# A change to a kernel

A Trainium2 kernel in raw Bass. Each change is traced through the code before it is run; then its result is given, and at the end why.

## The inputs

From the reference program:

~~~python
kernel_name = 'mk_xattn_ffn_d1_seqx_r4_74d694'
~~~

The reference program's inputs, by name, type and shape:

~~~text
x: float32 [16, 256, 256]
ctx_1024: float32 [16, 256, 256]
L0_xattn_Wq: float32 [256, 256]
L0_xattn_bq: float32 [256]
L0_xattn_Wk: float32 [256, 256]
L0_xattn_bk: float32 [256]
L0_xattn_Wv: float32 [256, 256]
L0_xattn_bv: float32 [256]
L0_xattn_Wo: float32 [256, 256]
L0_xattn_bo: float32 [256]
L0_ffn_ln1_w: float32 [256]
L0_ffn_ln2_w: float32 [256]
L0_ffn_wqkv: float32 [384, 256]
L0_ffn_wo: float32 [256, 256]
L0_ffn_gate_w: float32 [8, 256]
L0_ffn_w13: float32 [8, 1024, 256]
L0_ffn_w2: float32 [8, 256, 512]
~~~

## The kernel

This version passes the check below. Parts that the changes do not touch are left out, as marked.

~~~python
from contextlib import ExitStack
import concourse.bass as bass
import numpy as np
from concourse import mybir
F32 = mybir.dt.float32
F32R = mybir.dt.float32r
I32 = mybir.dt.int32
U32 = mybir.dt.uint32
ALU = mybir.AluOpType
ACT = mybir.ActivationFunctionType
AX = mybir.AxisListType
P = 128
D = 256
DC = D // P
S = 256
TC = S // P
B = 16
PAIRS = B // 2
NH = 16
HD = D // NH
NKV = 4
# ... lines 22 to 26 left out
NT = B * TC
# ... lines 28 to 31 left out
class Sems:
# ... lines 33 to 38 left out
    def some(self, name, n):
        return [self.one(f"{name}{s}") for s in range(n)]
    def two(self, name):
        return self.some(name, 2)
# ... lines 43 to 64 left out
def project_first(nc, dram, const):
    with ExitStack() as ctx:
        def sb(name, shape, dt=F32):
            return ctx.enter_context(nc.sbuf_tensor(f"p1_{name}", shape, dt))
        sems = Sems(nc, ctx, "p1")
# ... lines 70 to 74 left out
        st = [sb(f"st{s}", [P, TC, 6]) for s in range(2)]
        mv = [sb(f"mv{s}", [P, TC, 2]) for s in range(2)]
# ... lines 77 to 86 left out
        pP = {n: [banks.take([P, 2, 256]) for s in range(2)] for n in "qkv"}
        w_in = sems.one("w_in")
        x_in, c_in = sems.two("x_in"), sems.two("c_in")
        stats, moments, eps_added, rstd = (sems.two(n) for n in ("stats", "moments", "eps_added", "rstd"))
        normed = sems.two("normed")
        turned_x, turned_c = sems.two("turned_x"), sems.two("turned_c")
        xT_out, cT_out = sems.two("xT_out"), sems.two("cT_out")
        proj = {n: sems.two(f"proj_{n}") for n in "qkv"}
        hi_out = {n: sems.two(f"hi_{n}") for n in "qk"}
        lo_out = {n: sems.two(f"lo_{n}") for n in "qk"}
        v_out = sems.two("v_out")
        qk_stored, v_stored = sems.two("qk_stored"), sems.two("v_stored")
        W_DMAS = 6 * 16
        with nc.Block() as block:
            @block.sync
            def _(sp):
                def load(i, s):
                    sp.dma_start(x[s][:], dram["x"][2 * i + s].rearrange("(t p) d -> p t d", p=P)).then_inc(x_in[s], 16)
                    sp.dma_start(c[s][:], dram["ctx"][2 * i + s].rearrange("(t p) d -> p t d", p=P)).then_inc(c_in[s], 16)
                def store(i, s):
                    b = 2 * i + s
                    for n in "qk":
                        sp.wait_ge(hi_out[n][s], DC * (i + 1))
                        sp.wait_ge(lo_out[n][s], DC * (i + 1))
                        for part, tile in (("h", hi), ("l", lo)):
                            sp.dma_start(dram[f"q1{n}{part}"][b].rearrange("(c p) t -> p c t", p=P),
                                         tile[n][s][:].bitcast(F32)).then_inc(qk_stored[s], 16)
                    sp.wait_ge(v_out[s], i + 1)
                    sp.dma_start(dram["q1v"][b].rearrange("(t p) n -> p t n", p=P),
                                 v[s][:].rearrange("p t h e -> p t (h e)")).then_inc(v_stored[s], 16)
                load(0, 0)
# ... lines 118 to 123 left out
                load(0, 1)
                with sp.Fori(0, PAIRS - 1) as i:
                    for s in range(2):
                        sp.wait_ge(normed[s], TC * (i + 1))
                        sp.wait_ge(turned_c[s], i + 1)
                        load(i + 1, s)
                    for s in range(2):
                        store(i, s)
                for s in range(2):
                    store(PAIRS - 1, s)
                for s in range(2):
                    sp.wait_ge(qk_stored[s], 4 * 16 * PAIRS)
                    sp.wait_ge(v_stored[s], 16 * PAIRS)
            @block.gpsimd
            def _(pool):
                with pool.Fori(0, PAIRS) as i:
                    for s in range(2):
                        pool.wait_ge(moments[s], TC * (i + 1))
                        nc.gpsimd.tensor_tensor(ve[s][:], mv[s][:, :, 1], const["eps"][:, 0:TC], ALU.add).then_inc(eps_added[s], 1)
# ... lines 143 to 145 left out
            def _(dve):
                with dve.Fori(0, PAIRS) as i:
                    for s in range(2):
                        dve.wait_ge(x_in[s], 16 * (i + 1))
                        for t in range(TC):
                            nc.vector.bn_stats(st[s][:, t, :], x[s][:, t, :]).then_inc(stats[s], 1)
                        dve.wait_ge(stats[s], TC * (i + 1))
                        carry(dve, const)
                        for t in range(TC):
                            nc.vector.bn_aggr(mv[s][:, t, :], st[s][:, t, :]).then_inc(moments[s], 1)
                    for s in range(2):
                        dve.wait_ge(rstd[s], i + 1)
                        dve.wait_ge(turned_x[s], i)
                        for t in range(TC):
                            nc.vector.tensor_scalar(xn[s][:, t, :], x[s][:, t, :], mv[s][:, t, 0:1], rs[s][:, t:t + 1],
# ... lines 161 to 165 left out
                    for s in range(2):
# ... lines 167 to 175 left out
                        nc.vector.tensor_tensor(
                            v[s][:], pP["v"][s][:].rearrange("p t (h e) -> p t h e", h=NH),
                            bv[:].rearrange("p (u h e) -> p u h e", u=1, h=NH).to_broadcast([P, TC, NH, HD]),
                            ALU.add).then_inc(v_out[s], 1)
            @block.scalar
            def _(act):
                act.wait_ge(w_in, W_DMAS)
                with act.Fori(0, PAIRS) as i:
# ... lines 184 to 195 left out
            def _(pe):
                pe.wait_ge(w_in, W_DMAS)
                with pe.Fori(0, PAIRS) as i:
# ... lines 199 to 211 left out
                    for s in range(2):
                        pe.wait_ge(cT_out[s], i + 1)
                        for n, w, src in (("k", wk, cT), ("v", None, cT), ("q", wq, xT)):
                            if n == "q":
                                pe.wait_ge(xT_out[s], i + 1)
                            if n == "v":
                                pe.wait_ge(v_out[s], i)
# ... lines 219 to 230 left out
def attention(nc, dram, const, tag, kv_heads, causal):
    SLOTS = 4
    LOOPS = B // SLOTS - 1
# ... lines 234 to 243 left out
    with ExitStack() as ctx:
        def sb(name, shape, dt=F32):
            return ctx.enter_context(nc.sbuf_tensor(f"{tag}_{name}", shape, dt))
        banks = Banks(const)
        phase_sems = Sems(nc, ctx, tag)
        sems = phase_sems.some
        qs = [sb(f"qs{u}", [P, HP, S], F32R) for u in range(SLOTS)]
        ks = [sb(f"ks{u}", [P, KG, S], F32R) for u in range(SLOTS)]
        vc = [sb(f"vc{u}", [P, TC, kv_heads, HD]) for u in range(SLOTS)]
        v = [sb(f"v{u}", [P, TC, kv_heads, VW]) for u in range(SLOTS)]
        mx = [sb(f"mx{r}", [P, NB1, P]) for r in range(2)]
        nmh = [sb(f"nmh{u}", [NH, S], F32R) for u in range(SLOTS)]
        nml = [sb(f"nml{u}", [NH, S], F32R) for u in range(SLOTS)]
# ... lines 257 to 264 left out
        qk_in, v_in, v_padded = sems("qk_in", SLOTS), sems("v_in", SLOTS), sems("v_padded", SLOTS)
        s1_ready, s1_used = sems("s1_ready", 2), sems("s1_used", 2)
        max_done = sems("max_done", 1)[0]
        nmh_done, relayed = sems("nmh_done", SLOTS), sems("relayed", SLOTS)
# ... lines 269 to 275 left out
        def items(u):
            found = []
            for p in range(HP):
                if p == 1 and u + 1 < B:
                    found.append((p, "turn", u + 1))
                if u + 2 < B:
# ... lines 282 to 288 left out
        LAST = [(0, "sums", (B - 1, 1))]
        STEP = len(items(1))
        assert SLOTS * STEP % 2 == 0
        def numbered(i, u):
            n = len(FIRST) + sum(len(items(k)) for k in range(u))
            return [(p, what, x, (n + k) % 2, SLOTS * STEP // 2 * i + (n + k) // 2) for k, (p, what, x) in enumerate(items(u))]
        def first_items():
            return [(p, what, x, k % 2, k // 2) for k, (p, what, x) in enumerate(FIRST)]
        def last_items():
            n = len(FIRST) + sum(len(items(k)) for k in range(B))
            return [(0, what, x, (n + k) % 2, (n + k) // 2) for k, (_, what, x) in enumerate(LAST)]
        def steps(eng, step):
            step(0, 0)
            with eng.Fori(0, LOOPS) as i:
                for u in range(1, SLOTS + 1):
                    step(i, u)
            for u in range(SLOTS * LOOPS + 1, B):
                step(0, u)
        with nc.Block() as block:
            @block.sync
            def _(sp):
                def load(i, u):
                    b, k = SLOTS * i + u, u % SLOTS
                    for par in range(2):
                        r0 = 64 * par
                        for row, part in ((0, "h"), (HD, "l"), (2 * HD, "h")):
                            src = dram[f"{tag}q{part}"][b].rearrange("(j e r) t -> e r j t", e=2, r=HD)[par]
                            sp.dma_start(qs[k][r0 + row:r0 + row + HD, :, :].bitcast(F32), src).then_inc(qk_in[k], 16)
                        for row, part in ((0, "h"), (HD, "h"), (2 * HD, "l")):
                            if kv_heads == NH:
                                src = dram[f"{tag}k{part}"][b].rearrange("(j e r) t -> e r j t", e=2, r=HD)[par]
                            else:
                                src = dram[f"{tag}k{part}"][b].rearrange("(j r) t -> r j t", r=HD)
                            sp.dma_start(ks[k][r0 + row:r0 + row + HD, :, :].bitcast(F32), src).then_inc(qk_in[k], 16)
                    sp.dma_start(vc[k][:].rearrange("p t h e -> p t (h e)"),
                                 dram[f"{tag}v"][b].rearrange("(t p) n -> p t n", p=P)).then_inc(v_in[k], 16)
                def relay(u, q, m):
                    sp.wait_ge(s1_used[q], m + 1)
                    for par in range(2):
                        for k, part in enumerate((nmh, nml)):
                            row = 64 * par + 3 * HD + k
                            sp.dma_start(qs[u % SLOTS][row:row + 1, :, :].bitcast(F32),
                                         part[u % SLOTS][par * HP:(par + 1) * HP, :].bitcast(F32)).then_inc(relayed[u % SLOTS], 16)
                def store(i, u):
                    b = SLOTS * i + u
                    for h in range(2):
                        sp.wait_ge(o_out[h], b + 1)
                    carry(sp, const)
                    sp.dma_start(dram[f"{tag}o"][b].rearrange("(t p) d -> p t d", p=P),
                                 o[u % 2][:].rearrange("p t h e -> p t (h e)")).then_inc(o_stored[u % 2], 16)
# ... lines 339 to 342 left out
                def step(i, u):
                    if u + 3 < B:
                        sp.wait_ge(w_used[QUADS - 1], SLOTS * i + u)
                        carry(sp, const)
                        load(i, u + 3)
                    relays(numbered(i, u))
                    if u > 0:
                        store(i, u - 1)
                sp.wait_ge(k_ones, 4)
                for u in range(3):
                    load(0, u)
                relays(first_items())
                steps(sp, step)
                store(0, B - 1)
                for r in range(2):
                    sp.wait_ge(o_stored[r], 16 * B // 2)
            @block.gpsimd
            def _(pool):
                for u in range(SLOTS):
# ... lines 362 to 364 left out
                def pad(i, u):
                    k = u % SLOTS
                    pool.wait_ge(v_in[k], 16 * (i + u // SLOTS + 1))
                    carry(pool, const)
                    nc.gpsimd.tensor_copy(v[k][:, :, :, 0:HD], vc[k][:]).then_inc(v_padded[k], 1)
                def step(i, u):
                    if u + 2 < B:
                        pad(i, u + 2)
                    if causal:
                        for p in range(HP):
                            n = HP * u + p
                            pool.wait_ge(exp_done[n % 2], HP * SLOTS // 2 * i + n // 2 + 1)
# ... lines 377 to 387 left out
            def _(dve):
# ... lines 389 to 396 left out
                def negate(i, u, q, m):
                    k, g = u % SLOTS, i + u // SLOTS
# ... lines 399 to 404 left out
                def normalise(i, u, h, q, m):
                    b = SLOTS * i + u
# ... lines 407 to 410 left out
                    dve.wait_ge(o_stored[u % 2], 16 * ((SLOTS // 2) * i + u // 2))
# ... lines 412 to 424 left out
                for u in range(SLOTS):
# ... lines 426 to 436 left out
            def _(act):
                def exponentials(i, u, p):
                    n, g = HP * u + p, p // 2
                    q = n % 2
                    act.wait_ge(s2_ready[q], HP * SLOTS // 2 * i + n // 2 + 1)
                    act.wait_ge(w_used[g], SLOTS * i + u)
                    nc.scalar.activation(w[g][:, 2 * (p % 2):2 * (p % 2) + 2, :], ps2[q][:, :, 0:W2], ACT.Exp,
                                         scale=SCALE).then_inc(exp_done[q], 1)
                def sums_out(i, u, h):
                    b = SLOTS * i + u
# ... lines 447 to 457 left out
                sums_out(0, B - 1, 1)
            @block.tensor
            def _(pe):
                def scores_for_max(u, h, q):
                    k = u % SLOTS
# ... lines 463 to 473 left out
                def scores(i, u, h):
                    n = HP * u + h // 2
                    q, k = n % 2, u % SLOTS
                    r0, j = 64 * (h % 2), h // 2
                    if h == 0:
                        pe.wait_ge(relayed[k], RELAY_DMAS * (i + u // SLOTS + 1))
                    if h % 2 == 0:
                        pe.wait_ge(exp_done[q], HP * SLOTS // 2 * i + n // 2)
# ... lines 482 to 488 left out
                def weigh(i, u, g):
                    b, h, k = SLOTS * i + u, g // 2, u % SLOTS
                    for p in (2 * g, 2 * g + 1):
                        n = HP * u + p
                        pe.wait_ge(exp_done[n % 2], HP * SLOTS // 2 * i + n // 2 + 1)
                    if causal:
                        pe.wait_ge(masked[g], b + 1)
                    if g == 0:
                        pe.wait_ge(v_padded[k], i + u // SLOTS + 1)
# ... lines 498 to 507 left out
                def handle(i, found, p):
                    for at, what, x, q, m in found:
                        if at != p:
                            continue
                        if what == "score" and x[1] == 0:
                            pe.wait_ge(qk_in[x[0] % SLOTS], QK_DMAS * (i + x[0] // SLOTS + 1))
                        if what == "turn" and causal:
                            pe.wait_ge(max_done, SLOTS * i + x + 1)
                        if what == "turn" and not causal and x in (0, B - 1):
                            pe.wait_ge(s1_used[1 - q], m + q)
                        if what == "sums":
                            pe.wait_ge(oT_out[x[1]], SLOTS * i + x[0] + 1)
# ... lines 520 to 527 left out
                                for g in range(2):
                                    at0 = (2 * t + g) * P
                                    mm = nc.tensor.transpose(ps1[q][:, at0:at0 + P], oT[x[1]][:, g, t * P:(t + 1) * P], const["ident"][:])
                        mm.then_inc(s1_ready[q], 1)
                        yield
                def step(i, u):
                    found = numbered(i, u)
                    for p in range(HP):
                        beside = handle(i, found, p)
                        next(beside, None)
                        scores(i, u, 2 * p)
                        next(beside, None)
                        scores(i, u, 2 * p + 1)
                        for _ in beside:
                            pass
                        if p == 0 and u > 0:
                            weigh(i, u - 1, QUADS - 1)
                        if p in (2, 4, 6):
                            weigh(i, u, p // 2 - 1)
                for _ in handle(0, first_items(), 0):
                    pass
                steps(pe, step)
                weigh(0, B - 1, QUADS - 1)
                for _ in handle(0, last_items(), 0):
                    pass
        phase_sems.clear()
# ... lines 554 to 559 stand in the diff
        banks = Banks(const)
        sems = Sems(nc, ctx, "p3")
        wo = sb("wo", [P, DC, D])
        wqkv = sb("wqkv", [P, DC, QKV])
# ... lines 564 to 592 stand in the diff
        with nc.Block() as block:
# ... lines 594 to 604 stand in the diff
                        sp.dma_start(dram[n][b].rearrange("(t p) d -> p t d", p=P), tile[s][:]).then_inc(x1z_stored[s], 16)
                    for n, tile, ready in (("q2qh", qh, qh_out), ("q2ql", ql, ql_out)):
                        sp.wait_ge(ready[s], i + 1)
                        sp.dma_start(dram[n][b].rearrange("(c p) t -> p c t", p=P), tile[s][:].bitcast(F32)).then_inc(stored[s], 16)
                    for n, tile, ready in (("q2kh", kh, kh_out), ("q2kl", kl, kl_out)):
                        sp.wait_ge(ready[s], i + 1)
                        carry(sp, const)
                        sp.dma_start(dram[n][b], tile[s][:].bitcast(F32)).then_inc(stored[s], 16)
                    sp.dma_start(dram["q2v"][b].rearrange("(t p) n -> p t n", p=P),
                                 qkv[s][:, :, ROPED * HD:QKV]).then_inc(stored[s], 16)
                load(0, 0)
                for tile, n in ((wo, "wo1"), (wqkv, "wqkv")):
                    sp.dma_start(tile[:], dram[n].rearrange("(c p) o -> p c o", p=P)).then_inc(w_in, 16)
                for tile, n in ((cos, "cos"), (sin, "sin")):
                    sp.dma_start(tile[:], dram[n].rearrange("(t p) e -> p t e", p=P)).then_inc(w_in, 16)
# ... lines 620 to 648 stand in the diff
                        chain = [(sc[s][:, 0, :], var, eps, ALU.add), (sc[s][:, 1, :], sc[s][:, 0, :], half, ALU.pow),
                                 (sc[s][:, 2, :], var, sc[s][:, 1, :], ALU.mult), (sc[s][:, 3, :], sc[s][:, 2, :], sc[s][:, 1, :], ALU.mult),
                                 (sc[s][:, 4, :], sc[s][:, 3, :], eps, ALU.add), (sc[s][:, 5, :], sc[s][:, 4, :], half, ALU.pow)]
                        for k, (out, in0, in1, op) in enumerate(chain):
# ... lines 653 to 659 stand in the diff
                                                ALU.add).then_inc(roped[s], 1)
# ... lines 661 to 668 stand in the diff
                        nc.vector.tensor_tensor(x1[s][:], po[:], xb[s][:], ALU.add).then_inc(x1_out[s], 1)
                        dve.wait_ge(x1_out[s], i + 1)
                        for t in range(TC):
                            nc.vector.bn_stats(st[s][:, t, :], x1[s][:, t, :]).then_inc(stats[s], 1)
                        dve.wait_ge(stats[s], TC * (i + 1))
# ... lines 674 to 680 stand in the diff
                                                          ALU.subtract, ALU.mult)
                        ins.then_inc(z_out[s], 1)
                        dve.wait_ge(z_out[s], i + 1)
                        dve.wait_ge(h_turned[s], i)
                        for t in range(TC):
# ... lines 686 to 692 stand in the diff
                            heads = pp[t][:, 0:ROPED * HD].rearrange("p (h e) -> p h e", e=HD)
                            def table(tile, e0, e1):
                                return tile[:, t:t + 1, e0:e1].to_broadcast([P, ROPED, e1 - e0])
                            nc.vector.tensor_tensor(qc[s][:, t, :, :], heads, table(cos, 0, HD), ALU.mult).then_inc(roped_c[s], 1)
# ... lines 697 to 703 stand in the diff
                        dve.wait_ge(kh_out[s], i + 1)
# ... lines 705 to 726 stand in the diff
                        nc.scalar.copy(kh[s][:], pk[0:NKV * HD, :]).then_inc(kh_out[s], 1)
            @block.tensor
            def _(pe):
                pe.wait_ge(w_in, W_DMAS)
                def turn(out, src):
                    for c in range(DC):
# ... lines 733 to 768 stand in the diff
                                mm = nc.tensor.transpose(out, qkv[s][:, t, c * P:(c + 1) * P], const["ident"][:])
                        mm.then_inc(qk_turned[s], 1)
        sems.clear()
def finish_attention(nc, dram, const):
    with ExitStack() as ctx:
        def sb(name, shape, dt=F32):
            return ctx.enter_context(nc.sbuf_tensor(f"p5_{name}", shape, dt))
        banks = Banks(const)
        sems = Sems(nc, ctx, "p5")
        wo = sb("wo", [P, DC, D])
        gate = sb("gate", [P, DC, E])
        ln2 = sb("ln2", [P, D])
        a = [sb(f"a{s}", [P, TC, D]) for s in range(2)]
        x1 = [sb(f"x1{s}", [P, TC, D]) for s in range(2)]
        z = [sb(f"z{s}", [P, TC, D]) for s in range(2)]
        aT = [sb(f"aT{s}", [P, DC, S]) for s in range(2)]
        z2 = [sb(f"z2{s}", [P, TC, D]) for s in range(2)]
        r = [sb(f"r{s}", [P, TC, D]) for s in range(2)]
        sq = [sb(f"sq{s}", [P, TC, D]) for s in range(2)]
        ms = [sb(f"ms{s}", [P, TC]) for s in range(2)]
        sc = [sb(f"sc{s}", [P, 3, TC]) for s in range(2)]
        h = [sb(f"h{s}", [P, TC, D]) for s in range(2)]
        hT = [sb(f"hT{s}", [P, DC, S]) for s in range(2)]
        pa = [banks.take([P, DC, S]) for s in range(2)]
        po = [banks.take([P, TC, D]) for s in range(2)]
        ph = [banks.take([P, DC, S]) for s in range(2)]
        pl = [banks.take([P, TC, E]) for s in range(2)]
        w_in = sems.one("w_in")
        (a_in, xz_in, a_turned, aT_out, wo_done, z2_out, r_out, squared, scaled, h_out, h_turned, hT_out, logits_done,
         logits_out, r_stored, h_stored) = (
            sems.two(n) for n in ("a_in", "xz_in", "a_turned", "aT_out", "wo_done", "z2_out", "r_out", "squared", "scaled",
                                  "h_out", "h_turned", "hT_out", "logits_done", "logits_out", "r_stored", "h_stored"))
        W_DMAS = 3 * 16
        with nc.Block() as block:
            @block.sync
            def _(sp):
                def load(i, s):
                    b = 2 * i + s
                    sp.dma_start(a[s][:], dram["q2o"][b].rearrange("(t p) d -> p t d", p=P)).then_inc(a_in[s], 16)
                    sp.dma_start(z[s][:], dram["z"][b].rearrange("(t p) d -> p t d", p=P)).then_inc(xz_in[s], 16)
                    sp.dma_start(x1[s][:], dram["x1"][b].rearrange("(t p) d -> p t d", p=P)).then_inc(xz_in[s], 16)
                def store(i, s):
                    b = 2 * i + s
                    for n, tile, ready, done in (("r", r, r_out, r_stored), ("h2", h, h_out, h_stored)):
                        sp.wait_ge(ready[s], i + 1)
                        carry(sp, const)
                        sp.dma_start(dram[n][b].rearrange("(t p) d -> p t d", p=P), tile[s][:]).then_inc(done[s], 16)
                load(0, 0)
# ... lines 817 to 819 left out
                load(0, 1)
                with sp.Fori(0, PAIRS - 1) as i:
                    for s in range(2):
                        sp.wait_ge(a_turned[s], i + 1)
                        sp.wait_ge(r_out[s], i + 1)
                        carry(sp, const)
                        load(i + 1, s)
                    for s in range(2):
                        store(i, s)
                for s in range(2):
                    store(PAIRS - 1, s)
                for s in range(2):
                    sp.wait_ge(r_stored[s], 16 * PAIRS)
                    sp.wait_ge(h_stored[s], 16 * PAIRS)
            @block.gpsimd
            def _(pool):
                with pool.Fori(0, PAIRS) as i:
                    for s in range(2):
# ... lines 838 to 840 left out
                        nc.gpsimd.tensor_tensor(r[s][:], x1[s][:], z2[s][:], ALU.add).then_inc(r_out[s], 1)
                    for s in range(2):
                        pool.wait_ge(squared[s], TC * (i + 1))
                        chain = [(sc[s][:, 0, :], ms[s][:], const["inv_d"][:, 0:TC], ALU.mult),
                                 (sc[s][:, 1, :], sc[s][:, 0, :], const["eps"][:, 0:TC], ALU.add),
                                 (sc[s][:, 2, :], sc[s][:, 1, :], const["neg_half"][:, 0:TC], ALU.pow)]
# ... lines 847 to 851 left out
            def _(dve):
                dve.wait_ge(w_in, W_DMAS)
                with dve.Fori(0, PAIRS) as i:
                    for s in range(2):
                        dve.wait_ge(wo_done[s], i + 1)
# ... lines 857 to 859 left out
                    for s in range(2):
                        dve.wait_ge(scaled[s], 3 * (i + 1))
                        dve.wait_ge(h_stored[s], 16 * i)
                        for t in range(TC):
                            ins = nc.vector.scalar_tensor_tensor(h[s][:, t, :], z2[s][:, t, :], sc[s][:, 2, t:t + 1], ln2[:],
# ... lines 865 to 870 left out
            def _(act):
                with act.Fori(0, PAIRS) as i:
                    for s in range(2):
                        act.wait_ge(a_turned[s], i + 1)
                        act.wait_ge(wo_done[s], i)
                        nc.scalar.copy(aT[s][:], pa[s][:]).then_inc(aT_out[s], 1)
# ... lines 877 to 881 left out
                    for s in range(2):
                        act.wait_ge(h_turned[s], i + 1)
                        act.wait_ge(logits_done[s], i)
                        nc.scalar.copy(hT[s][:], ph[s][:]).then_inc(hT_out[s], 1)
            @block.tensor
            def _(pe):
# ... lines 888 to 893 left out
                with pe.Fori(0, PAIRS) as i:
                    for s in range(2):
                        pe.wait_ge(a_in[s], 16 * (i + 1))
                        pe.wait_ge(aT_out[s], i)
                        turn(pa[s], a[s]).then_inc(a_turned[s], 1)
                    for s in range(2):
                        pe.wait_ge(aT_out[s], i + 1)
                        pe.wait_ge(z2_out[s], i)
                        for t in range(TC):
                            for c in range(DC):
                                mm = nc.tensor.matmul(po[s][:, t, :], aT[s][:, c, t * P:(t + 1) * P], wo[:, c, :],
                                                      start=(c == 0), stop=(c == DC - 1))
                        mm.then_inc(wo_done[s], 1)
                    for s in range(2):
                        pe.wait_ge(h_out[s], i + 1)
                        pe.wait_ge(hT_out[s], i)
                        turn(ph[s], h[s]).then_inc(h_turned[s], 1)
                    for s in range(2):
                        pe.wait_ge(hT_out[s], i + 1)
                        pe.wait_ge(logits_out[s], i)
                        for t in range(TC):
                            for c in range(DC):
                                mm = nc.tensor.matmul(pl[s][:, t, :], hT[s][:, c, t * P:(t + 1) * P], gate[:, c, :],
# ... lines 917 to 919 left out
def route(nc, dram, const):
    with ExitStack() as ctx:
        def sb(name, shape, dt=F32):
            return ctx.enter_context(nc.sbuf_tensor(f"p6_{name}", shape, dt))
# ... lines 924 to 935 left out
        sems = Sems(nc, ctx, "p6")
# ... lines 937 to 945 left out
        with nc.Block() as block:
# ... lines 947 to 1004 left out
            def _(pe):
                pe.wait_ge(masks, 1)
                flat = m[:].rearrange("p t e -> p (t e)")
                nc.tensor.matmul(pc[:].rearrange("p t e -> p (t e)"), const["before"][:], flat, start=True, stop=True)
                nc.tensor.matmul(pt[:].rearrange("p t e -> p (t e)"), const["ones"][:], flat, start=True, stop=True).then_inc(counted, 1)
        sems.clear()
def dispatch(nc, dram, const):
    RING = 4
    with ExitStack() as ctx:
        h = [ctx.enter_context(nc.sbuf_tensor(f"p7_h{k}", [P, D], F32)) for k in range(RING)]
        sems = Sems(nc, ctx, "p7")
        h_in, sent = (sems.some(n, RING) for n in ("h_in", "sent"))
# ... lines 1017 to 1035 left out
def experts(nc, dram, const):
    LOOPS = (TILES - 2) // 2
    with ExitStack() as ctx:
        def sb(name, shape, dt=F32):
            return ctx.enter_context(nc.sbuf_tensor(f"p8_{name}", shape, dt))
        banks = Banks(const)
        sems = Sems(nc, ctx, "p8")
# ... lines 1043 to 1050 left out
        py = [banks.take([P, D]) for s in range(2)]
        (x_in, x_turned, xT_out, gate_done, up_done, silu_out, g_out, g_turned, gT_out, down_done, y_out, y_stored) = (
            sems.two(n) for n in ("x_in", "x_turned", "xT_out", "gate_done", "up_done", "silu_out", "g_out", "g_turned", "gT_out",
# ... lines 1054 to 1056 left out
        def steps(eng, step):
            step(0, 0)
            with eng.Fori(0, LOOPS) as i:
# ... lines 1060 to 1062 left out
        with nc.Block() as block:
            @block.sync
            def _(sp):
                def load(i, u):
                    sp.dma_start(x[u % 2][:], xs[2 * i + u]).then_inc(x_in[u % 2], 16)
                def store(i, u):
                    sp.wait_ge(y_out[u % 2], i + u // 2 + 1)
                    carry(sp, const)
                    sp.dma_start(ys[2 * i + u], y[u % 2][:]).then_inc(y_stored[u % 2], 16)
                def step(i, u):
                    if u + 2 < TILES and not (u == 2 and False):
                        sp.wait_ge(x_turned[u % 2], i + u // 2 + 1)
                        carry(sp, const)
                        load(i, u + 2)
                    if u > 0:
                        store(i, u - 1)
                load(0, 0)
                load(0, 1)
                step(0, 0)
                with sp.Fori(0, LOOPS - 1) as i:
# ... lines 1083 to 1086 left out
                store(0, TILES - 1)
# ... lines 1088 to 1131 left out
            def _(pe):
                def turn_x(i, u):
                    s, n = u % 2, i + u // 2
                    pe.wait_ge(x_in[s], 16 * (n + 1))
# ... lines 1136 to 1183 left out
def combine(nc, dram, const):
    RING = 4
    with ExitStack() as ctx:
        def sb(name):
            return [ctx.enter_context(nc.sbuf_tensor(f"p9_{name}{k}", [P, D], F32)) for k in range(RING)]
        sems = Sems(nc, ctx, "p9")
        r, y1, y2, t1, t2 = (sb(n) for n in ("r", "y1", "y2", "t1", "t2"))
        r_in, y_in, half, summed, stored = (sems.some(n, RING) for n in ("r_in", "y_in", "half", "summed", "stored"))
        rt = dram["r"].rearrange("b (t p) d -> (b t) p d", p=P)
        out = dram["out"].rearrange("b (t p) d -> (b t) p d", p=P)
        with nc.Block() as block:
            @block.sync
            def _(sp):
                for t in range(NT + 2):
# ... lines 1198 to 1202 left out
                    if t >= 2:
                        k, n = (t - 2) % RING, (t - 2) // RING
                        sp.wait_ge(summed[k], n + 1)
                        sp.dma_start(out[t - 2], t2[k][:]).then_inc(stored[k], 16)
                for k in range(RING):
                    sp.wait_ge(stored[k], 16 * (NT // RING))
# ... lines 1209 to 1219 left out
            def _(dve):
                for t in range(NT):
# ... lines 1222 to 1227 left out
                    if n:
                        dve.wait_ge(stored[k], 16 * n)
                    nc.vector.scalar_tensor_tensor(t2[k][:], y2[k][:], const["weight"][:, 1, t:t + 1], t1[k][:],
                                                   ALU.mult, ALU.add).then_inc(summed[k], 1)
def build(nc, dram):
    with ExitStack() as ctx:
        def internal(name, shape):
            dram[name] = nc.dram_tensor(name, shape, F32, kind="Internal").ap()
        for n in ("q1qh", "q1ql", "q1kh", "q1kl", "q2qh", "q2ql"):
            internal(n, [B, D, S])
        for n in ("q1v", "q1o", "q2o", "x1", "z", "r", "h2"):
            internal(n, [B, S, D])
        for n in ("q2kh", "q2kl"):
            internal(n, [B, NKV * HD, S])
        internal("q2v", [B, S, NKV * HD])
        internal("xs", [TILES * P, D])
        internal("ys", [TILES * P, D])
        const = {"carried": ctx.enter_context(nc.semaphore("carried")),
                 "w_experts_in": ctx.enter_context(nc.semaphore("w_experts_in"))}
        shapes = {"ident": [P, P], "ones": [P, P], "before": [P, P], "neg_half": [P, TC], "eps": [P, TC], "inv_d": [P, TC],
# ... lines 1248 to 1258 left out
        with nc.Block() as block:
            @block.gpsimd
            def _(pool):
                g = nc.gpsimd
                n = 0
                for name, value in (("neg_half", -0.5), ("eps", EPS), ("inv_d", 1.0 / D), ("ident", 0.0), ("ones", 1.0), ("before", 1.0),
                                    ("mask", 0.0), ("zero", 0.0)):
                    g.memset(const[name][:], value).then_inc(filled, 1)
                    n += 1
                pool.wait_ge(filled, n)
                g.affine_select(out=const["ident"][:], in_=const["ident"][:], compare_op=ALU.not_equal, fill=1.0, base=0,
                                pattern=[[-1, P]], channel_multiplier=1).then_inc(filled, 1)
                g.affine_select(out=const["before"][:], in_=const["before"][:], compare_op=ALU.is_gt, fill=0.0, base=0,
                                pattern=[[1, P]], channel_multiplier=-1).then_inc(filled, 1)
                g.affine_select(out=const["mask"][:], in_=const["mask"][:], compare_op=ALU.is_ge, fill=NEG, base=0,
                                pattern=[[-1, P]], channel_multiplier=1).then_inc(filled, 1)
                g.iota(const["iota_e"][:], pattern=[[1, E]], base=0, channel_multiplier=0, allow_small_or_imprecise_dtypes=True).then_inc(filled, 1)
                g.iota(const["iota_less"][:], pattern=[[1, E]], base=-E, channel_multiplier=0, allow_small_or_imprecise_dtypes=True).then_inc(filled, 1)
                g.iota(const["iota_j"][:], pattern=[[1, TILES]], base=0, channel_multiplier=0, allow_small_or_imprecise_dtypes=True).then_inc(filled, 1)
            @block.vector
            def _(dve):
                dve.wait_ge(filled, 14)
                nc.vector.tensor_copy(const["ident_r"][:], const["ident"][:]).then_inc(filled, 1)
                nc.vector.memset(const["mask_r"][:, 0:P].bitcast(F32), 0.0).then_inc(filled, 1)
                for c in (1, 2):
                    nc.vector.tensor_copy(const["mask_r"][:, c * P:(c + 1) * P], const["mask"][:]).then_inc(filled, 1)
            @block.scalar
            def _(act):
                act.wait_ge(filled, 14)
                act.dma_start(dram["xs"].rearrange("(j p) d -> p j d", p=P),
# ... lines 1289 to 1297 stand in the diff
                for e in range(E):
                    act.dma_start(const["w13"][:, e], dram["w13"][e].rearrange("(c p) o -> p c o", p=P)).then_inc(const["w_experts_in"], 16)
                    act.dma_start(const["w2"][:, e], dram["w2"][e].rearrange("(c p) o -> p c o", p=P)).then_inc(const["w_experts_in"], 16)
                act.wait_ge(xs_zeroed, 16)
        attention(nc, dram, const, "q2", NKV, True)
        finish_attention(nc, dram, const)
        route(nc, dram, const)
        dispatch(nc, dram, const)
        experts(nc, dram, const)
        combine(nc, dram, const)
def kernel(**inputs):
    import numpy as _np
    import concourse.bacc as _bacc
    from concourse import mybir as _mybir
    from concourse.bass_utils import run_bass_kernel_spmd as _run
    nc = _bacc.Bacc("TRN2", target_bir_lowering=False, num_devices=1)
    def as_is(name):
        return _np.ascontiguousarray(inputs[name])
    def turned(name):
        return _np.ascontiguousarray(_np.swapaxes(_np.asarray(inputs[name]), -1, -2))
    inv_freq = _np.float32(1.0) / _np.float32(10000.0) ** (_np.arange(0, HD, 2, dtype=_np.float32) / _np.float32(HD))
    angle = _np.arange(S, dtype=_np.float32)[:, None] * inv_freq[None, :]
    cos = _np.concatenate([_np.cos(angle), _np.cos(angle)], axis=-1)
    sin = _np.concatenate([-_np.sin(angle), _np.sin(angle)], axis=-1)
    data = {"x": as_is("x"), "ctx": as_is("ctx_1024"),
            "wq1": turned("L0_xattn_Wq"), "bq": as_is("L0_xattn_bq"), "wk1": turned("L0_xattn_Wk"), "bk": as_is("L0_xattn_bk"),
# ... lines 1324 to 1327 left out
    dram = {n: nc.dram_tensor(f"in_{n}", a.shape, _mybir.dt.from_np(a.dtype), kind="ExternalInput").ap() for n, a in data.items()}
    dram["out"] = nc.dram_tensor("out_0", (B, S, D), F32, kind="ExternalOutput").ap()
# ... lines 1330 to 1332 left out
~~~

## The check

Each version is built for the chip and then run in the instruction-level simulator with its race detector on. The run must end, and the outputs must be finite and agree with the reference within bounds. A version can fail by a data race, a semaphore race, a deadlock, NaN or inf, wrong values, a read of memory that it has not written, or a refusal by the build. The simulator fills memory that was never written with NaN and refuses most reads of bytes that still belong to an earlier tile. The race detector takes semaphore waits and drains, with what follows from them, as order. Queue order serves between TensorE's matmuls and transposes, except in the row-tile case below; on another engine it does not order a compute instruction's write after an earlier compute instruction's read, whatever the distance. It also counts as data races, when nothing orders them, two engines on one PSUM bank and 32-partition quadrant, reads included; two matmuls from different row tiles of one tiling mode into one bank and quadrant; and two Pool instructions in which different Q7 cores both read or both write the same 16 partitions, the cores being counted from each operand's start partition. A wait on an engine's compute instruction covers its earlier compute instructions. Most reads of SBUF or PSUM bytes last written under another tensor's name are refused, padding included.

## Change 1, to the kernel above

~~~diff
--- before.py
+++ after.py
@@ -554,6 +554,10 @@
 def middle(nc, dram, const):
     QKV = (NH + 2 * NKV) * HD
     ROPED = NH + NKV
+    SLOTS = 4
+    TURNS = B // SLOTS
+    def before(s):
+        return (s - 1) % SLOTS
     with ExitStack() as ctx:
         def sb(name, shape, dt=F32):
             return ctx.enter_context(nc.sbuf_tensor(f"p3_{name}", shape, dt))
@@ -564,29 +568,29 @@
         bo = sb("bo", [P, D])
         ln1 = sb("ln1", [P, D])
         cos, sin = sb("cos", [P, TC, HD]), sb("sin", [P, TC, HD])
-        a = [sb(f"a{s}", [P, TC, D]) for s in range(2)]
-        x = [sb(f"x{s}", [P, TC, D]) for s in range(2)]
-        xb = [sb(f"xb{s}", [P, TC, D]) for s in range(2)]
-        aT = [sb(f"aT{s}", [P, DC, S]) for s in range(2)]
-        x1 = [sb(f"x1{s}", [P, TC, D]) for s in range(2)]
-        st = [sb(f"st{s}", [P, TC, 6]) for s in range(2)]
-        mv = [sb(f"mv{s}", [P, TC, 2]) for s in range(2)]
-        sc = [sb(f"sc{s}", [P, 6, TC]) for s in range(2)]
-        z = [sb(f"z{s}", [P, TC, D]) for s in range(2)]
-        h = [sb(f"h{s}", [P, TC, D]) for s in range(2)]
-        hT = [sb(f"hT{s}", [P, DC, S]) for s in range(2)]
-        qc = [sb(f"qc{s}", [P, TC, ROPED, HD]) for s in range(2)]
-        qr = [sb(f"qr{s}", [P, TC, ROPED, HD]) for s in range(2)]
-        qkv = [sb(f"qkv{s}", [P, TC, QKV]) for s in range(2)]
-        qh, ql = ([sb(f"{n}{s}", [P, DC, S], F32R) for s in range(2)] for n in ("qh", "ql"))
-        kh, kl = ([sb(f"{n}{s}", [NKV * HD, S], F32R) for s in range(2)] for n in ("kh", "kl"))
+        a = [sb(f"a{s}", [P, TC, D]) for s in range(SLOTS)]
+        x = [sb(f"x{s}", [P, TC, D]) for s in range(SLOTS)]
+        xb = [sb(f"xb{s}", [P, TC, D]) for s in range(SLOTS)]
+        aT = [sb(f"aT{s}", [P, DC, S]) for s in range(SLOTS)]
+        x1 = [sb(f"x1{s}", [P, TC, D]) for s in range(SLOTS)]
+        st = [sb(f"st{s}", [P, TC, 6]) for s in range(SLOTS)]
+        mv = [sb(f"mv{s}", [P, TC, 2]) for s in range(SLOTS)]
+        sc = [sb(f"sc{s}", [P, 6, TC]) for s in range(SLOTS)]
+        z = [sb(f"z{s}", [P, TC, D]) for s in range(SLOTS)]
+        h = [sb(f"h{s}", [P, TC, D]) for s in range(SLOTS)]
+        hT = [sb(f"hT{s}", [P, DC, S]) for s in range(SLOTS)]
+        qc = [sb(f"qc{s}", [P, TC, ROPED, HD]) for s in range(SLOTS)]
+        qr = [sb(f"qr{s}", [P, TC, ROPED, HD]) for s in range(SLOTS)]
+        qkv = [sb(f"qkv{s}", [P, TC, QKV]) for s in range(SLOTS)]
+        qh, ql = ([sb(f"{n}{s}", [P, DC, S], F32R) for s in range(SLOTS)] for n in ("qh", "ql"))
+        kh, kl = ([sb(f"{n}{s}", [NKV * HD, S], F32R) for s in range(SLOTS)] for n in ("kh", "kl"))
         pa, po, ph = banks.take([P, DC, S]), banks.take([P, TC, D]), banks.take([P, DC, S])
         pp = [banks.take([P, 2 * S])[:, 0:QKV] for t in range(TC)]
         pq, pk = banks.take([P, DC, S]), banks.take([P, 2 * S])[:, 0:S]
         w_in = sems.one("w_in")
         (a_in, x_in, biased, a_turned, aT_out, wo_done, x1_out, stats, moments, scaled, z_out, h_out, h_turned, hT_out,
          qkv_done, v_out, roped_c, roped, qk_turned, qh_out, kh_out, ql_out, kl_out, stored, x1z_stored) = (
-            sems.two(n) for n in ("a_in", "x_in", "biased", "a_turned", "aT_out", "wo_done", "x1_out", "stats", "moments",
+            sems.some(n, SLOTS) for n in ("a_in", "x_in", "biased", "a_turned", "aT_out", "wo_done", "x1_out", "stats", "moments",
                                   "scaled", "z_out", "h_out", "h_turned", "hT_out", "qkv_done", "v_out", "roped_c", "roped",
                                   "qk_turned", "qh_out", "kh_out", "ql_out", "kl_out", "stored", "x1z_stored"))
         W_DMAS = 6 * 16
@@ -594,11 +598,11 @@
             @block.sync
             def _(sp):
                 def load(i, s):
-                    b = 2 * i + s
+                    b = SLOTS * i + s
                     sp.dma_start(a[s][:], dram["q1o"][b].rearrange("(t p) d -> p t d", p=P)).then_inc(a_in[s], 16)
                     sp.dma_start(x[s][:], dram["x"][b].rearrange("(t p) d -> p t d", p=P)).then_inc(x_in[s], 16)
                 def store(i, s):
-                    b = 2 * i + s
+                    b = SLOTS * i + s
                     for n, tile, ready in (("x1", x1, x1_out), ("z", z, z_out)):
                         sp.wait_ge(ready[s], i + 1)
                         carry(sp, const)
@@ -620,29 +624,29 @@
                 for tile, n in ((bo, "bo"), (ln1, "ln1")):
                     sp.dma_start(tile[:], dram[n].partition_broadcast(P)).then_inc(w_in, 16)
                 load(0, 1)
-                with sp.Fori(0, PAIRS - 1) as i:
-                    for s in range(2):
+                with sp.Fori(0, TURNS - 1) as i:
+                    for s in range(SLOTS):
                         sp.wait_ge(a_turned[s], i + 1)
                         sp.wait_ge(biased[s], i + 1)
                         carry(sp, const)
                         load(i + 1, s)
-                    for s in range(2):
+                    for s in range(SLOTS):
                         store(i, s)
-                for s in range(2):
-                    store(PAIRS - 1, s)
-                for s in range(2):
-                    sp.wait_ge(x1z_stored[s], 2 * 16 * PAIRS)
-                    sp.wait_ge(stored[s], 5 * 16 * PAIRS)
+                for s in range(SLOTS):
+                    store(TURNS - 1, s)
+                for s in range(SLOTS):
+                    sp.wait_ge(x1z_stored[s], 2 * 16 * TURNS)
+                    sp.wait_ge(stored[s], 5 * 16 * TURNS)
             @block.gpsimd
             def _(pool):
                 pool.wait_ge(w_in, W_DMAS)
-                with pool.Fori(0, PAIRS) as i:
-                    for s in range(2):
+                with pool.Fori(0, TURNS) as i:
+                    for s in range(SLOTS):
                         pool.wait_ge(x_in[s], 16 * (i + 1))
                         pool.wait_ge(x1_out[s], i)
                         nc.gpsimd.tensor_tensor(xb[s][:], x[s][:], bo[:].rearrange("p (t d) -> p t d", t=1).to_broadcast([P, TC, D]),
                                                 ALU.add).then_inc(biased[s], 1)
-                    for s in range(2):
+                    for s in range(SLOTS):
                         var = mv[s][:, :, 1]
                         eps, half = const["eps"][:, 0:TC], const["neg_half"][:, 0:TC]
                         pool.wait_ge(moments[s], TC * (i + 1))
@@ -653,7 +657,7 @@
                             if k:
                                 pool.wait_ge(scaled[s], len(chain) * i + k)
                             nc.gpsimd.tensor_tensor(out, in0, in1, op).then_inc(scaled[s], 1)
-                    for s in range(2):
+                    for s in range(SLOTS):
                         pool.wait_ge(roped_c[s], 3 * TC * (i + 1))
                         pool.wait_ge(stored[s], 5 * 16 * i)
                         nc.gpsimd.tensor_tensor(qkv[s][:, :, 0:ROPED * HD].rearrange("p t (h e) -> p t h e", e=HD), qc[s][:], qr[s][:],
@@ -661,8 +665,8 @@
             @block.vector
             def _(dve):
                 dve.wait_ge(w_in, W_DMAS)
-                with dve.Fori(0, PAIRS) as i:
-                    for s in range(2):
+                with dve.Fori(0, TURNS) as i:
+                    for s in range(SLOTS):
                         dve.wait_ge(wo_done[s], i + 1)
                         dve.wait_ge(biased[s], i + 1)
                         dve.wait_ge(x1z_stored[s], 2 * 16 * i)
@@ -674,7 +678,7 @@
                         carry(dve, const)
                         for t in range(TC):
                             nc.vector.bn_aggr(mv[s][:, t, :], st[s][:, t, :]).then_inc(moments[s], 1)
-                    for s in range(2):
+                    for s in range(SLOTS):
                         dve.wait_ge(scaled[s], 6 * (i + 1))
                         for t in range(TC):
                             ins = nc.vector.tensor_scalar(z[s][:, t, :], x1[s][:, t, :], mv[s][:, t, 0:1], sc[s][:, 1, t:t + 1],
@@ -686,7 +690,7 @@
                             ins = nc.vector.scalar_tensor_tensor(h[s][:, t, :], z[s][:, t, :], sc[s][:, 5, t:t + 1], ln1[:],
                                                                  ALU.mult, ALU.mult)
                         ins.then_inc(h_out[s], 1)
-                    for s in range(2):
+                    for s in range(SLOTS):
                         dve.wait_ge(qkv_done[s], i + 1)
                         dve.wait_ge(roped[s], i)
                         for t in range(TC):
@@ -697,7 +701,7 @@
                             H2 = HD // 2
                             nc.vector.tensor_tensor(qr[s][:, t, :, 0:H2], heads[:, :, H2:HD], table(sin, 0, H2), ALU.mult).then_inc(roped_c[s], 1)
                             nc.vector.tensor_tensor(qr[s][:, t, :, H2:HD], heads[:, :, 0:H2], table(sin, H2, HD), ALU.mult).then_inc(roped_c[s], 1)
-                    for s in range(2):
+                    for s in range(SLOTS):
                         dve.wait_ge(qh_out[s], i + 1)
                         dve.wait_ge(stored[s], 5 * 16 * i)
                         nc.vector.tensor_tensor(ql[s][:], pq[:], qh[s][:].bitcast(F32), ALU.subtract).then_inc(ql_out[s], 1)
@@ -705,22 +709,22 @@
                         nc.vector.tensor_tensor(kl[s][:], pk[0:NKV * HD, :], kh[s][:].bitcast(F32), ALU.subtract).then_inc(kl_out[s], 1)
             @block.scalar
             def _(act):
-                with act.Fori(0, PAIRS) as i:
-                    for s in range(2):
+                with act.Fori(0, TURNS) as i:
+                    for s in range(SLOTS):
                         act.wait_ge(a_turned[s], i + 1)
                         act.wait_ge(wo_done[s], i)
                         nc.scalar.copy(aT[s][:], pa[:]).then_inc(aT_out[s], 1)
-                    for s in range(2):
+                    for s in range(SLOTS):
                         act.wait_ge(h_turned[s], i + 1)
                         act.wait_ge(qkv_done[s], i)
                         nc.scalar.copy(hT[s][:], ph[:]).then_inc(hT_out[s], 1)
-                    for s in range(2):
+                    for s in range(SLOTS):
                         act.wait_ge(qkv_done[s], i + 1)
                         act.wait_ge(roped_c[s], 3 * TC * (i + 1))
                         act.wait_ge(stored[s], 5 * 16 * i)
                         for t in range(TC):
                             nc.scalar.copy(qkv[s][:, t, ROPED * HD:QKV], pp[t][:, ROPED * HD:QKV]).then_inc(v_out[s], 1)
-                    for s in range(2):
+                    for s in range(SLOTS):
                         act.wait_ge(qk_turned[s], i + 1)
                         act.wait_ge(stored[s], 5 * 16 * i)
                         nc.scalar.copy(qh[s][:], pq[:]).then_inc(qh_out[s], 1)
@@ -733,36 +737,36 @@
                         for t in range(TC):
                             mm = nc.tensor.transpose(out[:, c, t * P:(t + 1) * P], src[:, t, c * P:(c + 1) * P], const["ident"][:])
                     return mm
-                with pe.Fori(0, PAIRS) as i:
-                    for s in range(2):
+                with pe.Fori(0, TURNS) as i:
+                    for s in range(SLOTS):
                         pe.wait_ge(a_in[s], 16 * (i + 1))
-                        pe.wait_ge(aT_out[1 - s], i + s)
+                        pe.wait_ge(aT_out[before(s)], i + (s > 0))
                         turn(pa, a[s]).then_inc(a_turned[s], 1)
-                    for s in range(2):
+                    for s in range(SLOTS):
                         pe.wait_ge(aT_out[s], i + 1)
-                        pe.wait_ge(x1_out[1 - s], i + s)
+                        pe.wait_ge(x1_out[before(s)], i + (s > 0))
                         for t in range(TC):
                             for c in range(DC):
                                 mm = nc.tensor.matmul(po[:, t, :], aT[s][:, c, t * P:(t + 1) * P], wo[:, c, :],
                                                       start=(c == 0), stop=(c == DC - 1))
                         mm.then_inc(wo_done[s], 1)
-                    for s in range(2):
+                    for s in range(SLOTS):
                         pe.wait_ge(h_out[s], i + 1)
-                        pe.wait_ge(hT_out[1 - s], i + s)
+                        pe.wait_ge(hT_out[before(s)], i + (s > 0))
                         turn(ph, h[s]).then_inc(h_turned[s], 1)
-                    for s in range(2):
+                    for s in range(SLOTS):
                         pe.wait_ge(hT_out[s], i + 1)
-                        pe.wait_ge(v_out[1 - s], TC * (i + s))
+                        pe.wait_ge(v_out[before(s)], TC * (i + (s > 0)))
                         for t in range(TC):
                             for c in range(DC):
                                 mm = nc.tensor.matmul(pp[t][:], hT[s][:, c, t * P:(t + 1) * P], wqkv[:, c, :],
                                                       start=(c == 0), stop=(c == DC - 1))
                         mm.then_inc(qkv_done[s], 1)
-                    for s in range(2):
+                    for s in range(SLOTS):
                         pe.wait_ge(roped[s], i + 1)
                         pe.wait_ge(v_out[s], TC * (i + 1))
-                        pe.wait_ge(ql_out[1 - s], i + s)
-                        pe.wait_ge(kl_out[1 - s], i + s)
+                        pe.wait_ge(ql_out[before(s)], i + (s > 0))
+                        pe.wait_ge(kl_out[before(s)], i + (s > 0))
                         for t in range(TC):
                             for c in range(DC + 1):
                                 out = pq[:, c, t * P:(t + 1) * P] if c < DC else pk[:, t * P:(t + 1) * P]
@@ -1289,9 +1293,9 @@
                               const["zero"][:].rearrange("p (j d) -> p j d", j=1).to_broadcast([P, TILES, D])).then_inc(xs_zeroed, 16)
         project_first(nc, dram, const)
         attention(nc, dram, const, "q1", NH, False)
+        middle(nc, dram, const)
         for n, shape in (("w13", [P, E, DC, 2 * FF]), ("w2", [P, E, FC, D])):
             const[n] = ctx.enter_context(nc.sbuf_tensor(f"experts_{n}", shape, F32))
-        middle(nc, dram, const)
         with nc.Block() as block:
             @block.scalar
             def _(act):
~~~

### Trace

1. Hunks in order.
- `middle` gains `SLOTS = 4`, `TURNS = B // SLOTS` = 4, and `before(s)`.
- Seventeen tile lists, `a` to `kl`, go from two copies to four. The 25 semaphore families go from `sems.two(n)` to `sems.some(n, SLOTS)`. PSUM `pa, po, ph, pp, pq, pk` stay single.
- SP: `b = SLOTS * i + s` in `load` and `store`; the loop and tail run over `TURNS` and `range(SLOTS)`. The opening loads appear only as context lines.
- Pool, DVE and ACT loops: `TURNS` and `range(SLOTS)`, counts per slot unchanged.
- PE: `1 - s` becomes `before(s)`, and `i + s` becomes `i + (s > 0)`.
- `build`: `middle` runs before the allocation of `experts_w13` and `experts_w2`.

2. Does SBUF still hold the phase? Per slot and partition, `a, x, xb, aT, x1, z, h, hT` are 2048 bytes each, 16384 in all. `st, mv, sc` are 48 + 16 + 48 = 112. `qc` and `qr` are 2·20·16·4 = 2560 each. `qkv` is 2·384·4 = 3072. `qh, ql` are 2048 each and `kh, kl` 1024 each. The slot sum is 30832, and four slots take 123328. `wo` 2048, `wqkv` 3072, `bo` and `ln1` 1024 each, and `cos` and `sin` 128 each add 7424. The total is 130752 bytes, about 128 KiB, where the Trainium skill gives about 208 KiB usable. The printed constants (`ident`, `ones`, `before`, 512 each, `mask_r` 1536) are small, and the large expert weights are now allocated after the phase. Some constant shapes are left out, but a margin near 80 KiB separates this from a refusal.

3. Are there enough semaphores? 25 families times 4 is 100, plus `w_in`. `const` holds `carried` and `w_experts_in`, and the setup has `filled` and `xs_zeroed`. The skill gives 256 per core, and phase semaphores enter through the phase's `ctx`. The count stays well under 256.

4. Do the moved expert tensors meet stale bytes? `const[n] = ctx.enter_context(...)` now follows `middle`. The DMAs that write `const["w13"][:, e]` and `const["w2"][:, e]` stand in the ACT block after that allocation, and the named reader, `experts`, comes later. `middle` ends in its own block and `sems.clear()`. No printed line in `middle` names those tensors.

5. Do the PE bank handoffs order the single banks? For `pa`, turn i = 0: s=0 waits `aT_out[3] >= 0`; s=1 waits `aT_out[0] >= 1`; s=2 waits `aT_out[1] >= 1`; s=3 waits `aT_out[2] >= 1`. At i = 1, s=0 waits `aT_out[3] >= 1`, the last copy out of the prior turn. At i = 3, s=0 waits `aT_out[3] >= 3` and s=3 waits `aT_out[2] >= 4`. Each write to `pa` follows the copy of the item just before it. The same pattern with `x1_out`, `hT_out`, `TC * v_out`, `ql_out` and `kl_out` covers `po`, `ph`, `pp`, `pq` and `pk`. For `pp`, ACT's v copy waits for `roped_c[s] >= 3 * TC * (i + 1)`, so `v_out[before(s)]` also covers DVE's reads. The arithmetic of `before` is right.

6. Do the item indices cover the batch? b = 4i + s over i = 0..3, s = 0..3 gives 0..15. `store(TURNS - 1, s)` gives 12..15. The final waits `2 * 16 * TURNS` = 128 and `5 * 16 * TURNS` = 320 match two and five stores of 16 over four turns.

7. Who loads each item? Inside the SP loop, `load(i + 1, s)` for i = 0..2 gives turns 1..3, thus b = 4..15. Turn 0 therefore needs four loads before the loop. The prologue reads `load(0, 0)`, then the weight loads (`wo`, `wqkv`), the tables (`cos`, `sin`), `bo` and `ln1`, and `load(0, 1)`. Directly after it stands `with sp.Fori(0, TURNS - 1) as i:`. The SP block is printed whole between text and diff here. Is there any `load(0, 2)` or `load(0, 3)`? None appears, and no other engine increments `a_in` or `x_in` in the printed lines. Items 2 and 3 are never fetched ahead of the loop.

8. Trace the first turn. `w_in` receives six DMAs of 16, so `W_DMAS` = 96 is met. PE s=0: `a_in[0] >= 16` is met and `a_turned[0]` becomes 1. ACT copies, `aT_out[0]` becomes 1. PE s=1: `a_in[1] >= 16` and `aT_out[0] >= 1` are met, and `a_turned[1]` becomes 1. PE s=2: `pe.wait_ge(a_in[2], 16 * (i + 1))` needs 16, and the value is 0.

9. Can SP still raise it? SP i=0, s=0: `a_turned[0] >= 1` and `biased[0] >= 1` are met, since Pool has passed `x_in[0] >= 16`; `load(1, 0)` goes out. s=1 likewise issues `load(1, 1)`. s=2: `sp.wait_ge(a_turned[2], i + 1)` needs 1. That increment comes only from PE's `turn(pa, a[2])`, which waits for `a_in[2]`. The only increment of `a_in[2]` would be SP's `load(1, 2)`, after this very wait. The cycle is closed.

10. Where are the others? Pool stops at `pool.wait_ge(x_in[2], 16)`. ACT stops at `act.wait_ge(a_turned[2], 1)`. DVE waits for `wo_done[0] >= 1`, which PE reaches only after all four turns of `pa`. No engine has an independent path out.

11. Does anything fail before the stall? Loading `a[0]` again follows `a_turned[0]`, and loading `x[0]` again follows `biased[0]`, so the early reloads are ordered. PE did pass its `a_in[0] >= 16` before that second increment, and Pool its `x_in[0] >= 16`, so those waits meet only their own DMA. Reads of the unloaded `a[2]` and `x[2]` never execute because the waits hold them back, so no NaN or uninitialised read occurs. The stores of turn 0 are not reached.

12. Weighing: space, semaphores, bank handoffs and batch indices hold up. The prologue still primes two slots while the loop consumes four. The stall is certain on every schedule, at the first turn of `middle`: PE on `a_in[2]`, SP on `a_turned[2]`, Pool on `x_in[2]`. The forecast is a deadlock.

Verdict before the run: it deadlocks (chance of passing: 2 in 100).

### Result

The version deadlocked.

~~~text
DeadlockException: Deadlock detected!
simulate(): machine quiescent with 5 timeline(s) still parked — deadlock:
  Core 0: SP waits for PE, PE waits for SP.
  The program has branches, so an instruction said to be still to come may never run.
  Core 0: SP is stuck at I-2989 (EventSemaphore, just before kernel.py:602): p3_a_turned2 (Sem209) is 0 and must be >= 1. PE I-3547 (Matmult, kernel.py:738) would add 1, but comes 4 instructions after I-3543, where PE is stuck.
  Core 0: PE is stuck at I-3543 (EventSemaphore, just before kernel.py:738): p3_a_in2 (Sem197) is 0 and must be >= 16. SP I-2996 (DMACopy, kernel.py:602) would add 16, but comes 2 instructions after I-2989, where SP is stuck.
  Core 0: PL is stuck at I-3214 (EventSemaphore, just before kernel.py:647): p3_x_in2 (Sem201) is 0 and must be >= 16. SP I-2997 (DMACopy, kernel.py:603) would add 16, but comes 3 instructions after I-2989, where SP is stuck.
  Core 0: DVE is stuck at I-3310 (EventSemaphore, just before kernel.py:673): p3_wo_done0 (Sem215) is 0 and must be >= 1. PE I-3559 (Matmult, kernel.py:750) would add 1, but comes 14 instructions after I-3543, where PE is stuck.
  Core 0: ACT is stuck at I-3459 (EventSemaphore, just before kernel.py:716): p3_a_turned2 (Sem209) is 0 and must be >= 1. PE I-3547 (Matmult, kernel.py:738) would add 1, but comes 4 instructions after I-3543, where PE is stuck.
~~~

## Trying a fix

Step 7 found the missing opening loads, and step 9 the cycle: `p3_a_in2` is 0, PE needs 16, while SP needs 1 from `p3_a_turned2` before `load(1, 2)`. The prologue must load slots 2 and 3; `p3_x_in2` has the same cure.

~~~diff
--- before.py
+++ after.py
@@ -625,4 +625,6 @@
                     sp.dma_start(tile[:], dram[n].partition_broadcast(P)).then_inc(w_in, 16)
                 load(0, 1)
+                load(0, 2)
+                load(0, 3)
                 with sp.Fori(0, TURNS - 1) as i:
                     for s in range(SLOTS):
~~~

Four opening loads plus three loop turns of four fetch all 16 items once, so `a_in[s]` and `x_in[s]` reach 64 over four turns. The new loads write fresh slots and reuse nothing within the phase. Space and semaphore counts stay as they were. The main risk is a race in the later turns or in the left-out `carry` and `clear`, which the deadlock hid; the printed handoffs per slot show none, so a pass is likely. Chance of passing: 89 in 100.

The patched version passed the check.

The pass confirms that the two opening loads cure the deadlock, and that the deeper slots run free of races under the checker (not run on a chip). It tests the change and the patch together, so the move of the expert tensors is not proven alone. The patch adds no wait and gives up no part of the change. The two loads could equally stand just after `load(0, 0)`, ahead of the weights.

## Why change 1 failed

The rule comes from the code: a slot's first load must not wait for that slot's consumer. Before the change, `load(0, 0)` and `load(0, 1)` covered both slots, so each wait in SP's loop had an item already fetched behind it. A chip would hang too (not run): the Trainium skill's page on debugging hangs lists an unsatisfiable set of semaphore waits as a cause.

The trace in hindsight. Steps 7 to 9 decided it, and step 10 places the remaining engines as the message does.

Recounted: 30832 bytes per slot, 123328 for four, 7424 shared, 130752 in all; 100 semaphores plus `w_in`; items 4 to 15 loaded in the loop. One count is false: step 1 gives seventeen tile lists, but the diff takes eighteen from two copies to four (fourteen from `a` to `qkv`, then `qh`, `ql`, `kh`, `kl`). The byte sum of step 2 includes all eighteen, so the forecast is untouched.

Step 2 rested partly on constant shapes left out, and step 3 on semaphores of unprinted lines. The failing version was built, which settles both for it, and the patched version's pass supports the bank handoffs of step 5 under the checker.

To carry over. When a change raises the number of slots in a loop that loads one turn ahead, count the loads before the loop against the new slot count: each slot needs a first load that does not wait for its own consumer.
